# A change to a kernel

A Trainium2 kernel in raw Bass. Each change is traced through the code before it is run; then its result is given, and at the end why.

## The inputs

From the reference program:

~~~python
kernel_name = 'mk_vit_tower_d1_tok_img1024_r4_26cbeb'
~~~

The reference program's inputs, by name, type and shape:

~~~text
x: float32 [32, 3, 112, 112]
L0_tok_W: float32 [256, 768]
L0_tok_b: float32 [256]
L0_attn_w_attn: float32 [256, 768]
L0_attn_w_proj: float32 [256, 256]
L0_attn_lambda_q1: float32 [8]
L0_attn_lambda_q2: float32 [8]
L0_attn_lambda_k1: float32 [8]
L0_attn_lambda_k2: float32 [8]
L0_attn_gamma: float32 [16]
L0_ffn_Wg: float32 [16, 256]
L0_ffn_We_gate: float32 [16, 128, 256]
L0_ffn_We_up: float32 [16, 128, 256]
L0_ffn_We_down: float32 [16, 256, 128]
L0_ffn_Ws_gate: float32 [512, 256]
L0_ffn_Ws_up: float32 [512, 256]
L0_ffn_Ws_down: float32 [256, 512]
L0_ffn_Wsg: float32 [1, 256]
~~~

## The kernel

This version passes the check below. Parts that the changes do not touch are left out, as marked.

~~~python
from contextlib import ExitStack
import concourse.bass as bass
from concourse import mybir
F32 = mybir.dt.float32
F32R = mybir.dt.float32r
BF16 = mybir.dt.bfloat16
I32 = mybir.dt.int32
U32 = mybir.dt.uint32
ALU = mybir.AluOpType
ACT = mybir.ActivationFunctionType
AX = mybir.AxisListType
IMAGES, S, D, PIX = 32, 49, 256, 768
TOK = IMAGES * S
TT = 2 * S
NT = TOK // TT
WTP = 3
KP = PIX // 128
KD = D // 128
HP = 8
VW = 34
VN = 64
SLOT = 64
JT = SLOT + S
IC = JT + 1
NVX = 3
PARTS = 6
QPART = (0, 0, 1, 1, 0, 2)
KPART = (0, 1, 0, 1, 2, 0)
GI = 8
GRP = GI * S
NGRP = TOK // GRP
HALVES = 2 * IMAGES
NQK = 4 * NGRP
FIRST_QK = 6
E, TOPK, HID, SH_HID = 16, 2, 128, 512
BLK = 128
BX = 8
NBLK = (TOK * TOPK + E * (BLK - 1)) // BLK
ROW = D + 1
PADROW = 1 << 20
SH = 8 * S
NSH = TOK // SH
SB = SH_HID // 128
EGU = E * KD * 2 * HID
WE = EGU + E * D
SGU = SB * KD * 2 * HID
WSH = SGU + SB * D
STG = 1024
WSTG = 512
YG = 2
EPS = 1e-5
LAMBDA_INIT = 0.8 - 0.6
BIG = -1e30
C_ID = 0
C_UP = C_ID + 128
C_ONE = C_UP + 128
C_SEL = C_ONE + 128
C_MASK = C_SEL + 128
C_RESET = C_MASK + S
C_IOTA = C_RESET + E * NT
C_BLK = C_IOTA + E
C_TOK = C_BLK + NBLK
C_END = C_TOK + TOPK * NT
# ... lines 64 to 78 left out
def build(nc, xt, wt, tb, wa, wp, gam, lam, wg, we, wsh, cst, out):
    ctx = ExitStack()
    with ctx:
        V, A, T, G, SP = nc.vector, nc.scalar, nc.tensor, nc.gpsimd, nc.sync
        def sem(name):
            return ctx.enter_context(nc.semaphore(name))
        def bc(ap, shape):
            return ap.broadcast_to(shape)
        slots_x = nc.dram_tensor("slots_x", (NBLK * BLK, ROW), F32, kind="Internal").ap()
        picked = nc.dram_tensor("picked", (TOPK * TOK, D), F32, kind="Internal").ap()
# ... lines 89 to 91 left out
            def __init__(self, start, end):
                self.at, self.end = start, end
            def take(self, name, shape, dt=F32):
                size = 2 if dt == BF16 else 4
                for n in shape[1:]:
                    size *= n
                t = nc.alloc_sbuf_tensor_at(name, shape, dt, offset=self.at)
                self.at += (size + 31) // 32 * 32
                assert self.at <= self.end, (name, self.at - self.end)
                return t
# ... lines 102 to 132 left out
        ea = early.take
# ... lines 134 to 169 left out
        rs1 = [ea(f"rs1{n}", [TT, 1]) for n in range(2)]
        parts = ea("parts", [128, 4, 3, GRP], BF16)
        rest = ea("rest", [128, GRP])
        smax = [ea(f"smax{n}", [128, 8]) for n in range(2)]
        Sm = [ea(f"Sm{n}", [128, 4, 2, SLOT]) for n in range(2)]
        fc = Zone(early.at, ceiling)
        xr = [fc.take(f"xr{n}", [128, KP, TT]) for n in range(2)]
        x_h = [fc.take(f"x_h{n}", [128, KP, TT], F32R) for n in range(2)]
        PT = [ea(f"PT{n}", [JT, 4, IC]) for n in range(2)]
        on = ea("on", [128, 2, 8, 16])
        att = [ea(f"att{n}", [128, 2, HP, 16]) for n in range(2)]
        sq = ea("sq", [128, 2 * HP, 16])
        ao = ea("ao", [128, 2, HP, 16])
        aT_h = ea("aT_h", [128, 2, 2, S], F32R)
        aT_l = ea("aT_l", [128, 2, 2, S], F32R)
        assert fc.at <= early.at
        raw = [ea(f"raw{n}", [128, 2, 8, 17]) for n in range(2)]
        rz = [ea(f"rz{n}", [128, 2, 4, 2]) for n in range(2)]
        ms = ea("ms", [128, 2 * HP])
        ms2 = ea("ms2", [128, 2 * HP])
        rr = ea("rr", [128, 2 * HP])
        st2 = ea("st2", [TT, 6])
        mv2 = ea("mv2", [TT, 2])
        ve2 = ea("ve2", [TT, 1])
        rs2 = ea("rs2", [TT, 1])
        h2T = ea("h2T", [128, KD, TT])
        late = Zone(shared.at, ceiling)
        la = late.take
        we_h = la("we_h", [128, EGU], F32R)
        we_raw = Zone(late.at, ceiling).take("we_raw", [128, EGU])
        we_l = la("we_l", [128, EGU], F32R)
        sgl = la("sgl", [128, SH])
        hs = la("hs", [128, SH])
        hs_h = [la(f"hs_h{n}", [128, SB, SH], F32R) for n in range(2)]
        hs_l = [la(f"hs_l{n}", [128, SB, SH], F32R) for n in range(2)]
# ... lines 205 to 237 left out
        bank = [ctx.enter_context(nc.psum_tensor(f"bank{n}", [128, 512], F32)) for n in range(4)]
        pair = ctx.enter_context(nc.psum_tensor("pair", [128, 2, 512], F32))
        bank += [pair[:, n, :] for n in range(2)]
        bank += [ctx.enter_context(nc.psum_tensor(f"bank{n}", [128, 512], F32)) for n in (6, 7)]
# ... lines 242 to 248 left out
        pool_init = sem("pool_init")
# ... lines 250 to 255 left out
        hn_done, hn_turned, hT_hi, hT_lo = sem("hn_done"), sem("hn_turned"), sem("hT_hi"), sem("hT_lo")
        wa_hi, wa_lo, wp_g, wp_hi, wp_lo = sem("wa_hi"), sem("wa_lo"), sem("wp_g"), sem("wp_hi"), sem("wp_lo")
        lam_a, lam_b, lam_c, lam_d, lam_e = (sem(f"lam_{n}") for n in "abcde")
        v_made, v_kept = sem("v_made"), sem("v_kept")
        qk_made, part0, rest1, part1, part2 = (sem(n) for n in ("qk_made", "part0", "rest1", "part1", "part2"))
        q_stacked, k_stacked = ([sem(f"{m}_stacked{n}") for n in range(2)] for m in "qk")
        vx_made = sem("vx_made")
        scored, maxed, centred, turned, exped, weighed = (
            sem(n) for n in ("scored", "maxed", "centred", "turned", "exped", "weighed"))
        raw_kept, rz_done, on_done, att_done = (
            sem(n) for n in ("raw_kept", "rz_done", "on_done", "att_done"))
        sq_done, ms_done, ms2_done, rr_done = (sem(n) for n in ("sq_done", "ms_done", "ms2_done", "rr_done"))
        ao_done, ao_turned, aT_hi, aT_lo, projected = (
            sem(n) for n in ("ao_done", "ao_turned", "aT_hi", "aT_lo", "projected"))
        h2_done, st2_done, mv2_done, ve2_done, rs2_done = (
            sem(n) for n in ("h2_done", "st2_done", "mv2_done", "ve2_done", "rs2_done"))
        hn2_done, hn2_turned, h2T_done, h2T_hi, h2T_lo = (
            sem(n) for n in ("hn2_done", "hn2_turned", "h2T_done", "h2T_hi", "h2T_lo"))
        gated, logit_done = sem("gated"), sem("logit_done")
        topped = sem("topped")
# ... lines 276 to 291 left out
        def need(eng, s, value):
            if isinstance(value, int) and value <= 0:
                return
            eng.wait_ge(s, value)
        NG, NS = EGU // STG, WSH // WSTG
        DOWN_LAG = 5
        NU = NSH * SB
        assert NU == NT and NG * 2 == NU
        def pipeline(eng, steps, count, mod, lead, lag, peel, begin=None):
            def turn(b, q):
                if begin and q == 0:
                    begin(b)
                for ahead, step in steps:
                    if isinstance(b, int) and not 0 <= b + ahead < count:
                        continue
                    step(b + ahead, (q + ahead) % mod)
# ... lines 308 to 314 left out
        def blocks(eng, steps, begin=None):
            pipeline(eng, steps, NBLK, BX, 2, 2, BX, begin)
        def shared_expert(eng, gate_up, down, split=None):
            for u in range(NU + DOWN_LAG):
                if u < NU:
                    gate_up(u // SB, u % SB, u)
                    if split and u % 2 == 0:
                        split(u // 2)
                if u >= DOWN_LAG:
                    down(u - DOWN_LAG)
        QK_STEP = {7: 0, 8: 1, 9: 2, 10: 3, 13: 4, 14: 5}
        def tile_at(u, lag):
            t, r = divmod(u - lag, 4)
            return t if r == 0 and 0 <= t < NT else None
        def image_at(u, lag):
            i, r = divmod(u - lag, 2)
            return i if r == 0 and 0 <= i < IMAGES else None
        def product_at(u, lag):
            n, r = divmod(u - lag + 4 * FIRST_QK, 4)
            return n if r == 0 and FIRST_QK <= n < NQK else None
        LAST = 4 * (NT - 1) + 24
        def images_of(where):
            return where[:, 0:GI * (S + 1)].rearrange("p (a s) -> p a s", a=GI)[:, :, 0:S]
        def stacks(g):
            return 192 * (g // 2 + 1)
# ... lines 340 to 342 left out
            def load_x(i):
                need(sp, x_lo, i - 1)
                need(sp, x_hi, i - 1)
                sp.dma_start(xr[i % 2][:].rearrange("p k t -> p (k t)"), xt[i * 128:(i + 1) * 128, :]).then_inc(x_in[i % 2], 16)
# ... lines 347 to 391 left out
            def load_block(b):
                if b >= BX:
                    sp.wait_ge(b_turned, b - BX + 1)
                    sp.wait_ge(id_kept, b - BX + 1)
                sp.dma_start(bx[b % BX][:], slots_x[b * BLK:(b + 1) * BLK, :]).then_inc(bx_in[b % BX], 16)
# ... lines 397 to 409 left out
                    sp.dma_start(yt[g][:, k], picked[row0:row0 + YG * TT, :].rearrange("(t p) d -> p t d", t=YG)).then_inc(y_in[g], 16)
            for g in range(NT // YG):
                sp.wait_ge(fin_done, YG * (g + 1))
                sp.dma_start(out[g * YG * TT:(g + 1) * YG * TT, :].rearrange("(t p) d -> p t d", t=YG),
                             h[:, g * YG:(g + 1) * YG, :]).then_inc(fin_out, 16)
            sp.wait_ge(fin_out, 16 * NT // YG)
        @block.gpsimd
        def _(pool):
            G.memset(eps_1[:], EPS).then_inc(pool_init, 1)
            G.memset(half_neg[:], -0.5).then_inc(pool_init, 1)
            G.memset(eps_sq[:], 16.0 * EPS).then_inc(pool_init, 1)
            G.memset(pad[:, 0:D], 0.0).then_inc(pool_init, 1)
            G.memset(pad[:].bitcast(U32)[:, D:ROW], PADROW).then_inc(pool_init, 1)
            G.memset(woff[:], 0).then_inc(pool_init, 1)
            for n in range(2):
                G.memset(raw[n][:], 1.0).then_inc(pool_init, 1)
            for n in range(NVX):
                G.memset(vx[n][:], 0.0).then_inc(pool_init, 1)
            for n in range(2):
                G.memset(Sm[n][:, :, :, S:SLOT], BIG).then_inc(pool_init, 1)
            def split_lo(i):
                pool.wait_ge(x_hi, i + 1)
                need(pool, embedded, i - 1)
                G.tensor_tensor(x_l[i % 2][:], xr[i % 2][:], x_h[i % 2][:].bitcast(F32), ALU.subtract).then_inc(x_lo, 1)
            def h_inverse_root(i):
                b = i % 2
                pool.wait_ge(h_aggr, i + 1)
                need(pool, hn_done, i - 1)
                G.tensor_tensor(ve1[b][:], mv1[b][:, 1:2], eps_1[0:TT, :], ALU.add).then_inc(h_var, 1)
                pool.wait_ge(h_var, i + 1)
                G.tensor_tensor(rs1[b][:], ve1[b][:], half_neg[0:TT, 0:1], ALU.pow).then_inc(h_root, 1)
            def part_2(n):
                pool.wait_ge(part1, n + 1)
                G.tensor_tensor(parts[:, n % 4, 2, :], rest[:], parts[:, n % 4, 1, :], ALU.subtract).then_inc(part2, 1)
            def step(i):
                if i == 0:
                    split_lo(0)
                    split_lo(1)
                if i - 1 in QK_STEP:
                    part_2(QK_STEP[i - 1])
                if i + 2 < NT:
                    split_lo(i + 2)
                if i < NT:
                    h_inverse_root(i)
            def normalise(i):
                b = i % 2
                pool.wait_ge(rz_done, i + 1)
                need(pool, att_done, i)
                G.tensor_tensor(on[:].rearrange("p b m d -> p (b m) d"), raw[b][:].rearrange("p b m n -> p (b m) n")[:, :, 0:16],
                                bc(rz[b][:].rearrange("p b m j -> p (b m j)").unsqueeze(2), [128, 2 * HP, 16]), ALU.mult).then_inc(on_done, 1)
            def difference(i):
                pool.wait_ge(on_done, i + 1)
                o4 = on[:].rearrange("p b (m j) d -> p (b m) j d", j=2)
                need(pool, ao_done, i // 2 - 1)
                G.tensor_tensor(att[i // 2 % 2][:, i % 2], o4[:, :, 1, :], o4[:, :, 0, :], ALU.add).then_inc(att_done, 1)
            def att_of(t):
                return att[t % 2][:].rearrange("p i h d -> p (i h) d")
            def squares(t):
                pool.wait_ge(att_done, 2 * t + 2)
                need(pool, ms_done, t)
                G.tensor_tensor(sq[:], att_of(t), att_of(t), ALU.mult).then_inc(sq_done, 1)
            def head_norm(t):
                pool.wait_ge(ms_done, t + 1)
                G.tensor_tensor(ms2[:], ms[:], eps_sq[:], ALU.add).then_inc(ms2_done, 1)
                pool.wait_ge(ms2_done, t + 1)
                need(pool, ao_done, t)
                G.tensor_tensor(rr[:], ms2[:], half_neg[:], ALU.pow).then_inc(rr_done, 1)
                pool.wait_ge(rr_done, t + 1)
                need(pool, ao_turned, t)
                G.tensor_tensor(ao[:].rearrange("p i h d -> p (i h) d"), att_of(t),
                                bc(rr[:].unsqueeze(2), [128, 2 * HP, 16]), ALU.mult).then_inc(ao_done, 1)
            def h2_inverse_root(t):
                pool.wait_ge(mv2_done, t + 1)
                need(pool, hn2_done, t)
                G.tensor_tensor(ve2[:], mv2[:, 1:2], eps_1[0:TT, :], ALU.add).then_inc(ve2_done, 1)
                pool.wait_ge(ve2_done, t + 1)
                G.tensor_tensor(rs2[:], ve2[:], half_neg[0:TT, 0:1], ALU.pow).then_inc(rs2_done, 1)
            def h2_low(t):
                pool.wait_ge(h2T_hi, t + 1)
                tok = slice(t * TT, (t + 1) * TT)
                G.tensor_tensor(hn2T_l[:, :, tok], h2T[:], hn2T_h[:, :, tok].bitcast(F32), ALU.subtract).then_inc(h2T_lo, 1)
            padx = slots_x.rearrange("(n p r) d -> n p r d", p=128, r=5)
            def pad_rows(n):
                G.dma_start(padx[n:n + 1].rearrange("a p r d -> (a p) r d"), pad[:].unsqueeze(1).broadcast_to([128, 5, ROW])).then_inc(padded, 16)
            def slot(u):
                if (i := image_at(u, 4)) is not None:
                    normalise(i)
                    difference(i)
                if (t := tile_at(u, 7)) is not None:
                    squares(t)
                if (t := tile_at(u, 9)) is not None:
                    head_norm(t)
                if (t := tile_at(u, 14)) is not None:
                    h2_inverse_root(t)
                if (t := tile_at(u, 19)) is not None:
                    h2_low(t)
                if (n := product_at(u, 4)) is not None:
                    part_2(n)
                if u % 6 == 5 and u // 6 < NT // 2:
                    pad_rows(u // 6)
                if 54 <= u < 54 + 2 * NS and u % 2 == 0:
                    n = u // 2 - 27
                    pool.wait_ge(wsh_hi, n + 1)
                    cols = slice(n * WSTG, (n + 1) * WSTG)
                    G.tensor_tensor(wsh_l[:, cols], wsh_raw[:, cols], wsh_h[:, cols].bitcast(F32), ALU.subtract).then_inc(wsh_lo, 1)
# ... lines 515 to 533 left out
            def keep_id(b):
                q = b % BX
                pool.wait_ge(bx_in[q], 16 * (b // BX + 1))
                need(pool, by_out[q], 16 * (b // BX))
                G.tensor_copy(bid[q][:], bx[q][:].bitcast(U32)[:, D:ROW]).then_inc(id_kept, 1)
            ID_LEAD = 4
# ... lines 540 to 550 left out
        def _(act):
            A.preload_act_table_set("natural_log_exp_and_others")
            def split_x(i):
                act.wait_ge(x_in[i % 2], 16 * (i // 2) + 16)
                need(act, embedded, i - 1)
                A.activation(x_h[i % 2][:], xr[i % 2][:], ACT.Copy).then_inc(x_hi, 1)
            for n in range(WTP):
                k = slice(n * KP // WTP, (n + 1) * KP // WTP)
                if n == 0:
                    split_x(0)
                act.wait_ge(wt_in[n], 16)
                A.activation(wt_h[:, k], wraw[:].rearrange("p (k n) -> p k n", k=KP)[:, k], ACT.Copy).then_inc(wt_hi, 1)
            def keep_hT(i):
                act.wait_ge(hn_turned, i + 1)
                A.activation(hT_h[:, :, 2 * i:2 * i + 2, 0:S],
                             bank[4 + i % 2][:, 0:KD * TT].rearrange("p (k a s) -> p k a s", k=KD, a=2), ACT.Copy).then_inc(hT_hi, 1)
            def keep_v(i):
                act.wait_ge(v_made, i + 1)
                A.activation(vst[:, i, :], bank[2 + i % 2][:, 0:D], ACT.Copy).then_inc(v_kept, 1)
            def part_0(n, where):
                m, g = n % 4, n // 4
                act.wait_ge(qk_made, n + 1)
                if g:
                    act.wait_ge((q_stacked, k_stacked)[m // 2][(g - 1) % 2], stacks(g - 1))
                A.activation(parts[:, m, 0, :].rearrange("p (a s) -> p a s", a=GI), images_of(where), ACT.Copy, scale=0.125 if m < 2 else 1.0).then_inc(part0, 1)
            def part_1(n):
                act.wait_ge(rest1, n + 1)
                A.activation(parts[:, n % 4, 1, :], rest[:], ACT.Copy).then_inc(part1, 1)
            def vx_block(i):
                r = SLOT * (i % 2)
                act.wait_ge(pads_set, 2 * NVX)
                act.wait_ge(lam_e, 1)
                act.wait_ge(v_kept, i // 2 + 1)
                need(act, weighed, 2 * (i - NVX) + 2)
                for j in range(2):
                    A.activation(vx[i % NVX][SLOT * j:SLOT * j + S, j, 0:HP * VW].rearrange("p (h t n) -> p h t n", h=HP, t=2)[:, :, :, 0:16],
                                 vst[r:r + S, i // 2, :].rearrange("p (h t n) -> p h t n", h=HP, t=2), ACT.Copy,
                                 scale=neglam[r:r + S, 0:1] if j else 1.0).then_inc(vx_made, 1)
            def step(i):
                if 0 <= i - 3 < NT:
# ... lines 591 to 593 left out
                if i == 1:
                    act.wait_ge(wa_in, 16)
                    A.activation(wa_h[:], war[:], ACT.Copy).then_inc(wa_hi, 1)
                if i == 4:
                    act.wait_ge(lam_b, 1)
                    A.activation(laml[:], lam2[:], ACT.Exp).then_inc(lam_c, 1)
                    act.wait_ge(wp_g, 1)
                    A.activation(wp_h[:], wpg[:], ACT.Copy).then_inc(wp_hi, 1)
                if 0 <= i - 4 < NT:
                    keep_v(i - 4)
                if i - 1 in QK_STEP:
                    n = QK_STEP[i - 1]
                    part_0(n, bank[n % 2])
                    part_1(n)
            both_halves = pair[:].rearrange("p b (m n) -> p b m n", n=VN)
            def keep_weighed(i):
                b = i % 2
                act.wait_ge(weighed, 2 * i + 2)
                need(act, on_done, i - 1)
                act.wait_ge(pool_init, 13)
                for jj in range(2):
                    r = slice(SLOT * jj, SLOT if jj == 0 else JT)
                    A.activation(raw[b][r], both_halves[r, :, :, 17 * jj:17 * jj + 17], ACT.Copy).then_inc(raw_kept, 1)
            def exp_half(u):
                b = u % 2
                act.wait_ge(turned, u + 1)
                need(act, weighed, u - 1)
                A.activation(PT[b][:].rearrange("p a t -> p (a t)"), bank[2 + b][0:JT, 0:4 * IC], ACT.Exp).then_inc(exped, 1)
            def slot(u):
                if (i := image_at(u, 4)) is not None:
                    keep_weighed(i)
                if (t := tile_at(u, 20)) is not None:
                    act.wait_ge(gated, t + 1)
                    A.activation(logits[:, t, :], bank[7][0:TT, 0:E + 1], ACT.Copy).then_inc(logit_done, 1)
                if (n := product_at(u, 3)) is not None:
                    part_1(n)
                if (i := image_at(u, -1)) is not None:
                    vx_block(i)
                if 0 <= u - 1 < HALVES:
                    exp_half(u - 1)
                if (n := product_at(u, 1)) is not None:
                    part_0(n, bank[6])
                if (t := tile_at(u, 18)) is not None:
                    act.wait_ge(hn2_turned, t + 1)
                    need(act, h2T_lo, t)
                    need(act, gated, t)
                    A.activation(h2T[:].rearrange("p k t -> p (k t)"), bank[7][:, 0:KD * TT], ACT.Copy).then_inc(h2T_done, 1)
                    act.wait_ge(h2T_done, t + 1)
                    A.activation(hn2T_h[:, :, t * TT:(t + 1) * TT], h2T[:], ACT.Copy).then_inc(h2T_hi, 1)
                if (t := tile_at(u, 11)) is not None:
                    act.wait_ge(ao_turned, t + 1)
                    need(act, projected, t)
                    A.activation(aT_h[:], bank[6][:, 0:256].rearrange("p (i j t) -> p j i t", i=2, j=2)[:, :, :, 0:S],
                                 ACT.Copy).then_inc(aT_hi, 1)
                if 53 <= u < 53 + 2 * NS and u % 2 == 1:
                    n = u // 2 - 26
                    if n == 0:
                        act.wait_ge(wsh_in, 16)
                    A.activation(wsh_h[:, n * WSTG:(n + 1) * WSTG], wsh_raw[:, n * WSTG:(n + 1) * WSTG], ACT.Copy).then_inc(wsh_hi, 1)
            for i in range(NT + 1):
                step(i)
# ... lines 655 to 663 left out
            def split_expert(n):
                act.wait_ge(we_in[n // 2], 16)
                A.activation(we_h[:, n * STG:(n + 1) * STG], we_raw[:, n * STG:(n + 1) * STG], ACT.Copy).then_inc(w_hi, 1)
            def shared_gate_up(c, b, u):
                act.wait_ge(sh_g, u + 1)
                need(act, sh_h, u)
                A.activation(sgl[:], bank[(2 * b) % 4][:, 0:SH], ACT.Silu).then_inc(sh_silu, 1)
                act.wait_ge(sh_h, u + 1)
                need(act, sh_y, 4 * (c - 1))
                A.activation(hs_h[c % 2][:, b, :], hs[:], ACT.Copy).then_inc(sh_hi, 1)
            shared_expert(act, shared_gate_up, lambda t: None, split_expert)
            def block_hi(b, q):
                act.wait_ge(b_turned, b + 1)
                need(act, b_gu, b - 3)
                A.activation(bxT_h[q % 4][:].rearrange("p k t -> p (k t)"), bank[q % 2][:, 0:D], ACT.Copy).then_inc(b_hi, 1)
            def block_silu(b, q):
                par = q % 2
                act.wait_ge(b_gu, b + 1)
                need(act, b_h, b - 1)
                A.activation(bsg[par][:], bank[2 + par][:, 0:HID], ACT.Silu).then_inc(b_silu, 1)
            def block_hT(b, q):
                par = q % 2
                act.wait_ge(b_hturned, b + 1)
                need(act, b_y, b - 1)
                A.activation(bhT[par][:], bank[4 + par][:, 0:BLK], ACT.Copy).then_inc(b_hT, 1)
            blocks(act, [(2, block_hi), (0, block_silu), (-1, block_hT)])
        @block.vector
        def _(dve):
            def h_of(i):
                return h[:, i:i + 1, :].rearrange("p a n -> p (a n)")
            for t_ in (hT_h, hT_l):
                V.memset(t_[:].bitcast(F32).rearrange("p k a s -> p (k a) s")[:, :, S:SLOT], 0.0).then_inc(init_done, 1)
            dve.wait_ge(pool_init, 13)
            for n in range(NVX):
                for j in range(2):
                    v = vx[n][SLOT * j:SLOT * j + S, j, 0:HP * VW].rearrange("p (h t n) -> p h t n", h=HP, t=2)
                    V.memset(v[:, :, :, 16], 1.0).then_inc(pads_set, 1)
            for n in range(WTP):
                k = slice(n * KP // WTP, (n + 1) * KP // WTP)
                dve.wait_ge(wt_hi, n + 1)
                V.tensor_tensor(wt_l[:, k], wraw[:].rearrange("p (k n) -> p k n", k=KP)[:, k],
                                wt_h[:, k].bitcast(F32), ALU.subtract).then_inc(wt_lo, 1)
            def setup(i):
                if i == 1:
                    dve.wait_ge(small_in, 64)
                    V.tensor_tensor(lamt[:], lam_sb[:, 0:2, :], lam_sb[:, 2:4, :], ALU.mult).then_inc(lam_a, 1)
                    dve.wait_ge(lam_a, 1)
                    V.tensor_reduce(lam2[:], lamt[:], AX.X, ALU.add).then_inc(lam_b, 1)
# ... lines 712 to 714 left out
                if i == 3:
                    dve.wait_ge(wp_in, 16)
                    V.tensor_scalar(wpg[:], wpr[:], gam_sb[:], 4.0 * (1.0 - LAMBDA_INIT), ALU.mult, ALU.mult).then_inc(wp_g, 1)
                if i == 5:
                    dve.wait_ge(lam_c, 1)
# ... lines 720 to 724 left out
                if i == 6:
                    dve.wait_ge(cst_in, 16)
                    V.tensor_copy(sel_bf[:], cs[:, C_SEL:C_SEL + 128]).then_inc(init_done, 1)
                    V.tensor_copy(mask_bf[:], bc(cs[:, C_MASK:C_MASK + S].unsqueeze(1), [128, 8, S])).then_inc(init_done, 1)
                if i == 7:
                    V.tensor_copy(one_bf[:], cs[:, C_ONE:C_ONE + 128]).then_inc(init_done, 1)
# ... lines 731 to 734 left out
            def embed_out(i):
                b = i % 2
                dve.wait_ge(small_in, 64)
                dve.wait_ge(embedded, i + 1)
                V.tensor_tensor(h_of(i), bank[6 + b][0:TT, 0:D], bias[:], ALU.add).then_inc(h_done, 1)
                dve.wait_ge(h_done, i + 1)
                V.bn_stats(st1[b][:], h_of(i)).then_inc(h_stats, 1)
                dve.wait_ge(h_stats, i + 1)
                V.bn_aggr(mv1[b][:], st1[b][:]).then_inc(h_aggr, 1)
            def norm(i):
                b = i % 2
                dve.wait_ge(h_root, i + 1)
                need(dve, hn_turned, i - 1)
                V.tensor_scalar(hn[b][:], h_of(i), mv1[b][:, 0:1], rs1[b][:], ALU.subtract, ALU.mult).then_inc(hn_done, 1)
            def keep_lo(i):
                dve.wait_ge(hT_hi, i + 1)
                two = slice(2 * i, 2 * i + 2)
                V.tensor_tensor(hT_l[:, :, two, 0:S], bank[4 + i % 2][:, 0:KD * TT].rearrange("p (k a s) -> p k a s", k=KD, a=2),
                                hT_h[:, :, two, 0:S].bitcast(F32), ALU.subtract).then_inc(hT_lo, 1)
            def qk_rest(n, where):
                dve.wait_ge(part0, n + 1)
                need(dve, part2, n)
                V.scalar_tensor_tensor(rest[:].rearrange("p (a s) -> p a s", a=GI), images_of(where), 0.125 if n % 4 < 2 else 1.0,
                                       parts[:, n % 4, 0, :].rearrange("p (a s) -> p a s", a=GI),
                                       ALU.mult, ALU.subtract).then_inc(rest1, 1)
            def step(i):
                if 0 <= i - 3 < NT:
                    keep_lo(i - 3)
                if 0 <= i - 1 < NT:
                    norm(i - 1)
                if i - 1 in QK_STEP:
                    n = QK_STEP[i - 1]
                    qk_rest(n, bank[n % 2])
                if i < NT:
                    embed_out(i)
                setup(i)
            def score_of(u):
                return bank[u % 2][:, 0:8 * S].rearrange("p (m s) -> p m s", m=8)
            def row_max(u):
                dve.wait_ge(scored, u + 1)
                V.tensor_reduce(smax[u % 2][:], score_of(u), AX.X, ALU.max).then_inc(maxed, 1)
            def centre(u):
                b = u % 2
                dve.wait_ge(maxed, u + 1)
                need(dve, turned, u - 1)
                dve.wait_ge(pool_init, 13)
                V.tensor_tensor(Sm[b][:].rearrange("p m j s -> p (m j) s")[:, :, 0:S], score_of(u),
                                bc(smax[b][:].unsqueeze(2), [128, 8, S]), ALU.subtract).then_inc(centred, 1)
            def top2(i):
                dve.wait_ge(logit_done, i + 1)
                V.max(mx8[:, i, :], logits[:, i, 0:E]).then_inc(topped, 1)
                dve.wait_ge(topped, 2 * i + 1)
                V.max_index(ix8[:, i, :], mx8[:, i, :], logits[:, i, 0:E]).then_inc(topped, 1)
            def slot(u):
                if u < HALVES:
                    row_max(u)
                if (t := tile_at(u, 12)) is not None:
                    dve.wait_ge(aT_hi, t + 1)
                    need(dve, projected, t)
                    V.tensor_tensor(aT_l[:], bank[6][:, 0:256].rearrange("p (i j t) -> p j i t", i=2, j=2)[:, :, :, 0:S],
                                    aT_h[:].bitcast(F32), ALU.subtract).then_inc(aT_lo, 1)
                if (t := tile_at(u, 13)) is not None:
                    dve.wait_ge(projected, t + 1)
                    V.tensor_tensor(h_of(t), bank[7][0:TT, 0:D], h_of(t), ALU.add).then_inc(h2_done, 1)
                if (n := product_at(u, 2)) is not None:
                    qk_rest(n, bank[6])
                if (t := tile_at(u, 15)) is not None:
                    dve.wait_ge(rs2_done, t + 1)
                    V.tensor_scalar(hn2x[:, t, 0:D], h_of(t), mv2[:, 0:1], rs2[:], ALU.subtract, ALU.mult).then_inc(hn2_done, 1)
                if u < HALVES:
                    centre(u)
                if (t := tile_at(u, 13)) is not None:
                    dve.wait_ge(h2_done, t + 1)
                    V.bn_stats(st2[:], h_of(t)).then_inc(st2_done, 1)
                    dve.wait_ge(st2_done, t + 1)
                    V.bn_aggr(mv2[:], st2[:]).then_inc(mv2_done, 1)
                if (i := image_at(u, 4)) is not None:
                    dve.wait_ge(raw_kept, 2 * i + 2)
                    need(dve, on_done, i - 1)
                    V.reciprocal(rz[i % 2][:].rearrange("p b m j -> p b (m j)"), raw[i % 2][:, :, :, 16]).then_inc(rz_done, 1)
                if (t := tile_at(u, 8)) is not None:
                    dve.wait_ge(sq_done, t + 1)
                    need(dve, ms2_done, t)
                    V.tensor_reduce(ms[:], sq[:], AX.X, ALU.add).then_inc(ms_done, 1)
                if (t := tile_at(u, 23)) is not None:
                    top2(t)
            for i in range(NT + 1):
                step(i)
            slot(0)
# ... lines 824 to 829 left out
            def link(ins):
                done[0] += 1
                ins.then_inc(routing, 1)
                dve.wait_ge(routing, done[0])
# ... lines 834 to 841 left out
            link(V.reciprocal(w1[:], ed1[:]))
            V.tensor_tensor(w2[:], w1[:], ed[:], ALU.mult).then_inc(weights_known, 1)
            link(V.tensor_scalar(ez1[:], ez[:], 1.0, None, ALU.add))
            V.reciprocal(sig[:], ez1[:]).then_inc(weights_known, 1)
            dve.wait_ge(counted, 1)
            tot = bank[7][0:TT, 0:E * NT]
# ... lines 848 to 864 left out
            nq = NBLK // BX
            V.tensor_scalar(woff[:, 0:nq, 0:BX], eid[:], float(KD * 2 * HID), None, ALU.mult).then_inc(eids_known, 1)
            V.tensor_scalar(woff[:, 1:nq + 1, BX:BX + 2], eid[:, :, BX - 2:BX], float(D), None, ALU.mult).then_inc(eids_known, 1)
            V.tensor_scalar(woff[:, 0:nq, BX + 2:2 * BX], eid[:, :, 0:BX - 2], float(D), None, ALU.mult).then_inc(eids_known, 1)
            def split_expert(n):
                dve.wait_ge(w_hi, n + 1)
                V.tensor_tensor(we_l[:, n * STG:(n + 1) * STG], we_raw[:, n * STG:(n + 1) * STG], we_h[:, n * STG:(n + 1) * STG].bitcast(F32),
                                ALU.subtract).then_inc(w_lo, 1)
            dve.wait_ge(weights_known, 2)
            dve.wait_ge(padded, 16 * NT // 2)
            def shared_gate_up(c, b, u):
                dve.wait_ge(sh_silu, u + 1)
                dve.wait_ge(sh_u, u + 1)
                need(dve, sh_hi, u)
                need(dve, sh_lo, u)
                V.tensor_tensor(hs[:], sgl[:], bank[(2 * b + 1) % 4][:, 0:SH], ALU.mult).then_inc(sh_h, 1)
                dve.wait_ge(sh_hi, u + 1)
                need(dve, sh_y, 4 * (c - 1))
                V.tensor_tensor(hs_l[c % 2][:, b, :], hs[:], hs_h[c % 2][:, b, :].bitcast(F32), ALU.subtract).then_inc(sh_lo, 1)
            def shared_down(t):
                dve.wait_ge(sh_y, t + 1)
                V.scalar_tensor_tensor(h_of(t), bank[4 + t % 2][0:TT, 0:D], sig[:, t:t + 1], h_of(t),
                                       ALU.mult, ALU.add).then_inc(sh_acc, 1)
            shared_expert(dve, shared_gate_up, shared_down, split_expert)
            def block_lo(b, q):
                dve.wait_ge(b_hi, b + 1)
                V.tensor_tensor(bxT_l[q % 4][:].rearrange("p k t -> p (k t)"), bank[q % 2][:, 0:D],
                                bxT_h[q % 4][:].rearrange("p k t -> p (k t)").bitcast(F32), ALU.subtract).then_inc(b_lo, 1)
            def block_h(b, q):
                par = q % 2
                dve.wait_ge(b_silu, b + 1)
                need(dve, b_hturned, b - 1)
                V.tensor_tensor(bh[par][:], bsg[par][:], bank[2 + par][:, HID:2 * HID], ALU.mult).then_inc(b_h, 1)
            def block_keep(b, q):
                dve.wait_ge(b_y, b + 1)
                need(dve, by_out[q], 2 * b - 2 * q)
                V.tensor_copy(by[q][:], bank[6 + q % 2][:, 0:D]).then_inc(b_ykept, 1)
            blocks(dve, [(2, block_lo), (0, block_h), (-2, block_keep)])
            dve.wait_ge(sh_acc, NT)
            for t in range(NT):
                g, q = t // YG, t % YG
                dve.wait_ge(y_in[g], 32)
                V.scalar_tensor_tensor(h_of(t), yt[g][:, 0, q, :], w1[:, t:t + 1], h_of(t), ALU.mult, ALU.add).then_inc(part_sum, 1)
                dve.wait_ge(part_sum, t + 1)
                V.scalar_tensor_tensor(h_of(t), yt[g][:, 1, q, :], w2[:, t:t + 1], h_of(t), ALU.mult, ALU.add).then_inc(fin_done, 1)
        @block.tensor
        def _(pe):
            def product(out, pairs):
                n = 3 * len(pairs)
                for m, (lh, ll, rh, rl) in enumerate(pairs):
                    for q, (a, b) in enumerate(((lh, rh), (lh, rl), (ll, rh))):
                        last = T.matmul(out, a, b, start=(3 * m + q == 0), stop=(3 * m + q == n - 1))
                return last
            def embed(i):
                b = i % 2
                pe.wait_ge(x_lo, i + 1)
                need(pe, h_done, i - 1)
                for k in range(KP):
                    if i == 0 and k % (KP // WTP) == 0:
                        pe.wait_ge(wt_lo, k // (KP // WTP) + 1)
                    xh, xl, wh, wl = x_h[b][:, k, :], x_l[b][:, k, :], wt_h[:, k, :], wt_l[:, k, :]
                    for q, (lhs, rhs) in enumerate(((xh, wh), (xh, wl), (xl, wh))):
                        last = T.matmul(bank[6 + b][0:TT, 0:D], lhs, rhs, start=(k == 0 and q == 0), stop=(k == KP - 1 and q == 2))
                last.then_inc(embedded, 1)
            def turn_hn(i):
                b = i % 2
                pe.wait_ge(cst_in, 16)
                pe.wait_ge(hn_done, i + 1)
                need(pe, hT_lo, i - 1)
                for k in range(KD):
                    last = T.transpose(bank[4 + b][:, k * TT:(k + 1) * TT], hn[b][:, k * 128:(k + 1) * 128], ident[0:TT, 0:TT])
                last.then_inc(hn_turned, 1)
            def values(i):
                def tokens(t, k):
                    return t[:, k, 2 * i:2 * i + 2, :].rearrange("p a s -> p (a s)")
                pe.wait_ge(wa_lo, 1)
                pe.wait_ge(init_done, 2)
                pe.wait_ge(hT_lo, i + 1)
                need(pe, v_kept, i - 1)
                product(bank[2 + i % 2][:, 0:D], [(tokens(hT_h, k), tokens(hT_l, k), wa_h[:, k, 2 * D:], wa_l[:, k, 2 * D:])
                                                  for k in range(KD)]).then_inc(v_made, 1)
            def qk(n, where):
                g, m = divmod(n, 4)
                tok = slice(g * GI, (g + 1) * GI)
                w = slice(m * 128, (m + 1) * 128)
                pe.wait_ge(wa_lo, 1)
                pe.wait_ge(hT_lo, min(4 * (g + 1), NT))
                need(pe, rest1, n - 1)
                product(where[:, 0:GI * (S + 1)], [(wa_h[:, k, w], wa_l[:, k, w], hT_h[:, k, tok, 0:S + 1], hT_l[:, k, tok, 0:S + 1])
                                          for k in range(KD)]).then_inc(qk_made, 1)
            def step(i):
                if i < NT:
                    embed(i)
                if 0 <= i - 2 < NT:
                    turn_hn(i - 2)
                if 0 <= i - 3 < NT:
                    values(i - 3)
                if i in QK_STEP:
                    qk(QK_STEP[i], bank[QK_STEP[i] % 2])
# ... lines 964 to 978 left out
            def turn(u):
                b = u % 2
                pe.wait_ge(centred, u + 1)
                pe.wait_ge(v_kept, NT)
                need(pe, exped, u - 1)
                for m in range(4):
                    last = T.transpose(bank[2 + b][0:JT, m * IC:(m + 1) * IC], Sm[b][0:IC, m].rearrange("p j s -> p (j s)")[:, 0:JT], ident[0:IC, 0:IC])
                last.then_inc(turned, 1)
            def weigh(u):
                b, i = u % 2, u // 2
                pe.wait_ge(exped, u + 1)
                pe.wait_ge(vx_made, 2 * i + 2)
                need(pe, raw_kept, 2 * i)
                for m in range(4):
                    h0 = (4 * b + m) * VW
                    last = T.matmul(bank[4 + b][0:JT, m * 2 * VN:(m + 1) * 2 * VN].rearrange("p (j n) -> p j n", j=2), PT[b][:, m, 0:JT],
                                    vx[i % NVX][:, :, h0:h0 + VN], start=True, stop=True)
                last.then_inc(weighed, 1)
            def slot(u):
                if u < HALVES:
                    scores(u)
                if 0 <= u - 1 < HALVES:
                    turn(u - 1)
                if (n := product_at(u, 1)) is not None:
                    pe.wait_ge(h_done, NT)
                    need(pe, aT_lo, (u - 9) // 4)
                    qk(n, bank[6])
                if (t := tile_at(u, 18)) is not None:
                    pe.wait_ge(hn2_done, t + 1)
                    pe.wait_ge(h2_done, min((u - 10) // 4, NT))
                    need(pe, logit_done, t)
                    for k in range(KD):
                        end = T.transpose(bank[7][:, k * TT:(k + 1) * TT], hn2x[:, t, k * 128:(k + 1) * 128], ident[0:TT, 0:TT])
                    end.then_inc(hn2_turned, 1)
                if (t := tile_at(u, 11)) is not None:
                    pe.wait_ge(ao_done, t + 1)
                    pe.wait_ge(rest1, min((u + 25) // 4, NQK))
                    need(pe, aT_lo, t)
                    for i in range(2):
                        end = T.transpose(bank[6][:, i * 128:(i + 1) * 128], ao[:, i, :, :].rearrange("p h d -> p (h d)"), ident)
                    end.then_inc(ao_turned, 1)
                if (t := tile_at(u, 19)) is not None:
                    pe.wait_ge(h2T_done, t + 1)
                    for k in range(KD):
                        end = T.matmul(bank[7][0:TT, 0:E + 1], h2T[:, k, :], wg_sb[:, k, :], start=(k == 0), stop=(k == KD - 1))
                    end.then_inc(gated, 1)
                if 0 <= u - 2 < HALVES:
                    weigh(u - 2)
                if (t := tile_at(u, 12)) is not None:
                    pe.wait_ge(wp_lo, 1)
                    pe.wait_ge(aT_lo, t + 1)
                    need(pe, logit_done, min((u - 16) // 4, NT))
                    product(bank[7][0:TT, 0:D], [(aT_h[:, j].rearrange("p i t -> p (i t)"), aT_l[:, j].rearrange("p i t -> p (i t)"), wp_h[:, j, :], wp_l[:, j, :])
                                                 for j in range(2)]).then_inc(projected, 1)
                if u in SHARED_AT:
                    shared_product(*SHARED_AT[u])
            SHARED_AT = {66: (0, 0), 67: (0, 1), 69: (1, 0), 70: (1, 1)}
# ... lines 1036 to 1060 left out
            def shared_gate_up(c, b, u):
                if u >= 2:
                    shared_product(u, 0)
                    shared_product(u, 1)
            def shared_down(t):
                c, tt = divmod(t, SB)
                rows = slice(tt * TT, (tt + 1) * TT)
                pe.wait_ge(sh_lo, SB * c + SB)
                need(pe, sh_acc, t - 1)
                product(bank[4 + t % 2][0:TT, 0:D], [(hs_h[c % 2][:, b, rows], hs_l[c % 2][:, b, rows],
                                                      wsh_h[:, SGU + b * D:SGU + (b + 1) * D], wsh_l[:, SGU + b * D:SGU + (b + 1) * D])
                                                     for b in range(SB)]).then_inc(sh_y, 1)
# ... lines 1073 to 1079 left out
            def block_turn(b, q):
                par = q % 2
                pe.wait_ge(bx_in[q], 2 * b + 16 - 2 * q)
                need(pe, b_lo, b - 1)
                for k in range(KD):
                    last = T.transpose(bank[par][:, k * BLK:(k + 1) * BLK], bx[q][:, k * 128:(k + 1) * 128], ident)
                last.then_inc(b_turned, 1)
            offsets = [T.alloc_register(f"offset{n}") for n in range(2 * BX)]
            at = [None] * (2 * BX)
            def expert_weights(b):
                T.load(offsets, woff[:].rearrange("p a n -> p (a n)")[0:1, bass.ds(2 * b, 2 * BX)])
                for n in range(2 * BX):
                    low, high = (0, (E - 1) * KD * 2 * HID) if n < BX else (0, (E - 1) * D)
                    at[n] = T.snap(offsets[n], min_val=low, max_val=high)
            def block_gu(b, q):
                par = q % 2
                e = at[q]
                pe.wait_ge(b_lo, b + 1)
                need(pe, b_h, b - 1)
                product(bank[2 + par][:, 0:2 * HID], [(bxT_h[q % 4][:, k, :], bxT_l[q % 4][:, k, :],
                                                       we_h[:, bass.ds(e + k * 2 * HID, 2 * HID)],
                                                       we_l[:, bass.ds(e + k * 2 * HID, 2 * HID)])
                                                      for k in range(KD)]).then_inc(b_gu, 1)
            def block_hturn(b, q):
                par = q % 2
                pe.wait_ge(b_h, b + 1)
                need(pe, b_hT, b - 1)
                if isinstance(b, int) and b < 2:
                    pe.wait_ge(sh_acc, NT - 1 + b)
                T.transpose(bank[4 + par][:, 0:BLK], bh[par][:], ident).then_inc(b_hturned, 1)
            def block_down(b, q):
                par = q % 2
                e = at[BX + (q + 2) % BX]
                pe.wait_ge(b_hT, b + 1)
                need(pe, b_ykept, b - 1)
                T.matmul(bank[6 + par][:, 0:D], bhT[par][:], we_d[:, bass.ds(e, D)], start=True, stop=True).then_inc(b_y, 1)
            blocks(pe, [(2, block_turn), (0, block_gu), (-1, block_hturn), (-2, block_down)], begin=expert_weights)
def kernel(**inputs):
# ... lines 1118 to 1122 left out
    P_, G_ = 16, 7
# ... lines 1124 to 1129 left out
    def gate_up(w):
        return w.reshape(w.shape[0], 2 * HID, KD, 128).transpose(3, 0, 2, 1).reshape(128, -1)
    arrays = {
# ... lines 1133 to 1137 left out
        "gam": np.tile(a["L0_attn_gamma"], HP).reshape(128, 1),
# ... lines 1139 to 1146 left out
    aps = [nc.dram_tensor(k, v.shape, mb.dt.from_np(v.dtype), kind="ExternalInput").ap() for k, v in arrays.items()]
    aps.append(nc.dram_tensor("out", (TOK, D), F32, kind="ExternalOutput").ap())
# ... lines 1149 to 1152 left out
~~~

## The check

Each version is built for the chip and then run in the instruction-level simulator with its race detector on. The run must end, and the outputs must be finite and agree with the reference within bounds. A version can fail by a data race, a semaphore race, a deadlock, NaN or inf, wrong values, a read of memory that it has not written, or a refusal by the build. The simulator fills memory that was never written with NaN and refuses most reads of bytes that still belong to an earlier tile. The race detector takes semaphore waits and drains, with what follows from them, as order. Queue order serves between TensorE's matmuls and transposes, except in the row-tile case below; on another engine it does not order a compute instruction's write after an earlier compute instruction's read, whatever the distance. It also counts as data races, when nothing orders them, two engines on one PSUM bank and 32-partition quadrant, reads included; two matmuls from different row tiles of one tiling mode into one bank and quadrant; and two Pool instructions in which different Q7 cores both read or both write the same 16 partitions, the cores being counted from each operand's start partition. A wait on an engine's compute instruction covers its earlier compute instructions. Most reads of SBUF or PSUM bytes last written under another tensor's name are refused, padding included.

## Change 1, to the kernel above

~~~diff
--- before.py
+++ after.py
@@ -183,7 +183,6 @@
         aT_h = ea("aT_h", [128, 2, 2, S], F32R)
         aT_l = ea("aT_l", [128, 2, 2, S], F32R)
         assert fc.at <= early.at
-        raw = [ea(f"raw{n}", [128, 2, 8, 17]) for n in range(2)]
         rz = [ea(f"rz{n}", [128, 2, 4, 2]) for n in range(2)]
         ms = ea("ms", [128, 2 * HP])
         ms2 = ea("ms2", [128, 2 * HP])
@@ -262,8 +261,7 @@
         vx_made = sem("vx_made")
         scored, maxed, centred, turned, exped, weighed = (
             sem(n) for n in ("scored", "maxed", "centred", "turned", "exped", "weighed"))
-        raw_kept, rz_done, on_done, att_done = (
-            sem(n) for n in ("raw_kept", "rz_done", "on_done", "att_done"))
+        rz_done, on_done, att_done = (sem(n) for n in ("rz_done", "on_done", "att_done"))
         sq_done, ms_done, ms2_done, rr_done = (sem(n) for n in ("sq_done", "ms_done", "ms2_done", "rr_done"))
         ao_done, ao_turned, aT_hi, aT_lo, projected = (
             sem(n) for n in ("ao_done", "ao_turned", "aT_hi", "aT_lo", "projected"))
@@ -421,8 +419,6 @@
             G.memset(pad[:, 0:D], 0.0).then_inc(pool_init, 1)
             G.memset(pad[:].bitcast(U32)[:, D:ROW], PADROW).then_inc(pool_init, 1)
             G.memset(woff[:], 0).then_inc(pool_init, 1)
-            for n in range(2):
-                G.memset(raw[n][:], 1.0).then_inc(pool_init, 1)
             for n in range(NVX):
                 G.memset(vx[n][:], 0.0).then_inc(pool_init, 1)
             for n in range(2):
@@ -451,14 +447,8 @@
                     split_lo(i + 2)
                 if i < NT:
                     h_inverse_root(i)
-            def normalise(i):
-                b = i % 2
-                pool.wait_ge(rz_done, i + 1)
-                need(pool, att_done, i)
-                G.tensor_tensor(on[:].rearrange("p b m d -> p (b m) d"), raw[b][:].rearrange("p b m n -> p (b m) n")[:, :, 0:16],
-                                bc(rz[b][:].rearrange("p b m j -> p (b m j)").unsqueeze(2), [128, 2 * HP, 16]), ALU.mult).then_inc(on_done, 1)
             def difference(i):
-                pool.wait_ge(on_done, i + 1)
+                pool.wait_ge(on_done, 2 * i + 2)
                 o4 = on[:].rearrange("p b (m j) d -> p (b m) j d", j=2)
                 need(pool, ao_done, i // 2 - 1)
                 G.tensor_tensor(att[i // 2 % 2][:, i % 2], o4[:, :, 1, :], o4[:, :, 0, :], ALU.add).then_inc(att_done, 1)
@@ -493,7 +483,6 @@
                 G.dma_start(padx[n:n + 1].rearrange("a p r d -> (a p) r d"), pad[:].unsqueeze(1).broadcast_to([128, 5, ROW])).then_inc(padded, 16)
             def slot(u):
                 if (i := image_at(u, 4)) is not None:
-                    normalise(i)
                     difference(i)
                 if (t := tile_at(u, 7)) is not None:
                     squares(t)
@@ -605,23 +594,12 @@
                     n = QK_STEP[i - 1]
                     part_0(n, bank[n % 2])
                     part_1(n)
-            both_halves = pair[:].rearrange("p b (m n) -> p b m n", n=VN)
-            def keep_weighed(i):
-                b = i % 2
-                act.wait_ge(weighed, 2 * i + 2)
-                need(act, on_done, i - 1)
-                act.wait_ge(pool_init, 13)
-                for jj in range(2):
-                    r = slice(SLOT * jj, SLOT if jj == 0 else JT)
-                    A.activation(raw[b][r], both_halves[r, :, :, 17 * jj:17 * jj + 17], ACT.Copy).then_inc(raw_kept, 1)
             def exp_half(u):
                 b = u % 2
                 act.wait_ge(turned, u + 1)
                 need(act, weighed, u - 1)
                 A.activation(PT[b][:].rearrange("p a t -> p (a t)"), bank[2 + b][0:JT, 0:4 * IC], ACT.Exp).then_inc(exped, 1)
             def slot(u):
-                if (i := image_at(u, 4)) is not None:
-                    keep_weighed(i)
                 if (t := tile_at(u, 20)) is not None:
                     act.wait_ge(gated, t + 1)
                     A.activation(logits[:, t, :], bank[7][0:TT, 0:E + 1], ACT.Copy).then_inc(logit_done, 1)
@@ -693,7 +671,7 @@
                 return h[:, i:i + 1, :].rearrange("p a n -> p (a n)")
             for t_ in (hT_h, hT_l):
                 V.memset(t_[:].bitcast(F32).rearrange("p k a s -> p (k a) s")[:, :, S:SLOT], 0.0).then_inc(init_done, 1)
-            dve.wait_ge(pool_init, 13)
+            dve.wait_ge(pool_init, 11)
             for n in range(NVX):
                 for j in range(2):
                     v = vx[n][SLOT * j:SLOT * j + S, j, 0:HP * VW].rearrange("p (h t n) -> p h t n", h=HP, t=2)
@@ -777,9 +755,20 @@
                 b = u % 2
                 dve.wait_ge(maxed, u + 1)
                 need(dve, turned, u - 1)
-                dve.wait_ge(pool_init, 13)
+                dve.wait_ge(pool_init, 11)
                 V.tensor_tensor(Sm[b][:].rearrange("p m j s -> p (m j) s")[:, :, 0:S], score_of(u),
                                 bc(smax[b][:].unsqueeze(2), [128, 8, S]), ALU.subtract).then_inc(centred, 1)
+            both_halves = pair[:].rearrange("p b (m n) -> p b m n", n=VN)
+            def normalise(i):
+                z = rz[i % 2][:].rearrange("p b m j -> p b (m j)")
+                dve.wait_ge(weighed, 2 * i + 2)
+                V.reciprocal(z[0:JT], both_halves[0:JT, :, :, 16]).then_inc(rz_done, 1)
+                dve.wait_ge(rz_done, i + 1)
+                need(dve, att_done, i)
+                for jj in range(2):
+                    r = slice(SLOT * jj, SLOT if jj == 0 else JT)
+                    V.tensor_tensor(on[r], both_halves[r, :, :, 17 * jj:17 * jj + 16],
+                                    bc(z[r].unsqueeze(3), [r.stop - r.start, 2, 8, 16]), ALU.mult).then_inc(on_done, 1)
             def top2(i):
                 dve.wait_ge(logit_done, i + 1)
                 V.max(mx8[:, i, :], logits[:, i, 0:E]).then_inc(topped, 1)
@@ -809,9 +798,7 @@
                     dve.wait_ge(st2_done, t + 1)
                     V.bn_aggr(mv2[:], st2[:]).then_inc(mv2_done, 1)
                 if (i := image_at(u, 4)) is not None:
-                    dve.wait_ge(raw_kept, 2 * i + 2)
-                    need(dve, on_done, i - 1)
-                    V.reciprocal(rz[i % 2][:].rearrange("p b m j -> p b (m j)"), raw[i % 2][:, :, :, 16]).then_inc(rz_done, 1)
+                    normalise(i)
                 if (t := tile_at(u, 8)) is not None:
                     dve.wait_ge(sq_done, t + 1)
                     need(dve, ms2_done, t)
@@ -988,7 +975,7 @@
                 b, i = u % 2, u // 2
                 pe.wait_ge(exped, u + 1)
                 pe.wait_ge(vx_made, 2 * i + 2)
-                need(pe, raw_kept, 2 * i)
+                need(pe, on_done, 2 * i)
                 for m in range(4):
                     h0 = (4 * b + m) * VW
                     last = T.matmul(bank[4 + b][0:JT, m * 2 * VN:(m + 1) * 2 * VN].rearrange("p (j n) -> p j n", j=2), PT[b][:, m, 0:JT],
~~~

### Trace

1. Hunks in order.
 - Allocation: `raw` is dropped, so `rz`, `ms` and the later early tensors move down.
 - Semaphores: `raw_kept` is dropped.
 - Pool init: two `G.memset(raw[n][:], 1.0)` are dropped.
 - Pool: `normalise` is dropped; `difference(i)` waits `on_done` at 2i+2 instead of i+1; `slot` loses the call.
 - Activation: `keep_weighed` and its call are dropped, with its waits on `weighed`, `on_done` and `pool_init`.
 - Vector: both `pool_init` waits go from 13 to 11. A new `normalise(i)` reads `pair` (banks 4 and 5), writes `rz` and `on`, and increments `rz_done` once and `on_done` twice.
 - Tensor: `weigh` waits `on_done` at 2i instead of `raw_kept`.

2. Pool init count. The increments left are `eps_1`, `half_neg`, `eps_sq`, two on `pad`, and `woff` (6), then `vx` (3) and `Sm` (2). That makes 11. Before, with `raw`, it was 13. Both waits in the vector code say 11, and the only activation wait on 13 went with `keep_weighed`. No printed wait on 13 remains.

3. Shapes of the reciprocal. `z` is `rz[i % 2]` as [128, 2, 8]; `z[0:JT]` is [113, 2, 8]. `both_halves` is `pair` with 512 = 8 x 64, so `both_halves[0:JT, :, :, 16]` is [113, 2, 8]. One PSUM input, fp32, SBUF output: legal for the vector engine.

4. Denominator column. The old copy took columns `17 * jj : 17 * jj + 17`, so rows 64 to 112 used column 33 as denominator. The new code uses column 16 for all rows. Are these different values? The ones come from `V.memset(v[:, :, :, 16], 1.0)` with t = 0 and 1, which sets offsets 16 and 33 of each 34-wide head in the same partitions `SLOT * j : SLOT * j + S` and the same j. `vx_block` only rewrites offsets 0:16 of each t. Both columns therefore sum the same `PT[b][:, m, p]` against the same ones, and give the same number. The values agree.

5. Shapes of the multiplies. For jj = 0, r = 0:64, the input is columns 0:16, [64, 2, 8, 16]; for jj = 1, r = 64:113, it is columns 17:33, [49, 2, 8, 16]. `z[r].unsqueeze(3)` broadcasts to [64 or 49, 2, 8, 16], and `on[r]` has the same shape. Starts are partitions 0 and 64. One tensor input lies in PSUM and one in SBUF, so the limit of one PSUM tensor input, which the Trainium skill's page "PSUM — Partial Sum Buffer" gives, is kept.

6. Order around `pair`. For image 0, `weigh(0)` and `weigh(1)` run at slots 2 and 3 with `on_done` at value 0, skipped by `need`. The vector code at slot 4 waits `weighed` 2. `weigh(2)` at slot 4 waits `on_done` 2, reached when both multiplies of image 0 have ended, and these follow `rz_done` 1, so the reciprocal has ended as well. Middle trip, i = 15: `weigh(30)` waits 30, the total after image 14. Last, i = 31: `weigh(62)` waits 62, and the vector code at slot 66 waits `weighed` 64. No bank 4 or 5 overlap arises between the two engines. The later user `shared_down` waits `sh_lo`, which the vector engine posts after its last `normalise`.

7. `rz` and `on` reuse. Reciprocal i writes `rz[i % 2]`, last read by the multiplies of i-2. Before it, `normalise(i-1)` waited `att_done` i-1, which `difference(i-2)` posts after waiting `on_done` 2i-2. The read is over. The multiply reads `rz` after `dve.wait_ge(rz_done, i + 1)`. The write of `on` waits `att_done` i, so `difference(i-1)` has read it. Each edge is backed by a semaphore.

8. Deadlock? For image i the chain is `weighed` 2i+2, `rz_done` i+1, `on_done` 2i+2, `att_done` i+1, then the next `normalise`. `centre` stands before `normalise` in the vector slot, so the scores for the tensor engine's next `turn` do not wait on it. `difference(i)` also needs `ao_done` i//2 - 1, which earlier tiles post. No cycle forms.

9. Removed activation waits. `exp_half` has its own `need(act, weighed, u - 1)`, and `vx_block` has `pads_set` and its own `weighed` wait. `pads_set` follows the vector wait on `pool_init`. Nothing on the activation queue leaned on `keep_weighed`.

10. Which partitions of `on` are written? The old `normalise` wrote `on[:]`, all 128 partitions, from `raw[b]`, whose rows 113 to 127 held the 1.0 of the removed memset, as `keep_weighed` covered only 0:64 and 64:113. The reciprocal also covered all 128 rows. The new multiplies write `on[0:64]` and `on[64:113]`. No write of `on[113:128]` remains in the printed code, and none was needed before, since the whole tile used to be written. The eleven `pool_init` increments are all accounted for, so none of them hides one.

11. Who reads them? `difference` takes `o4 = on[:].rearrange(...)` and adds `o4[:, :, 1, :]` and `o4[:, :, 0, :]` over all 128 partitions into `att`. The first trip, `difference(0)` at slot 4, waits `on_done` 2 and then reads rows 113 to 127.

12. What lies there? `fc = Zone(early.at, ceiling)` starts where `PT` starts. `PT[n]` takes 4 x 114 x 4 = 1824 bytes, two take 3648, so `on` spans 3648 to 4672. `xr0` is 6 x 98 x 4 = 2352, padded to 2368, and `xr1` spans 2368 to 4720. All 1024 bytes of `on` lie inside `xr1`, which `load_x` fills over 128 partitions. Rows 113 to 127 at those bytes were last written under the name `xr1`, and the check refuses such a read. They hold finite pixels rather than NaN; the refusal of the stale read is what shows.

13. Would it matter further on? `att` feeds `squares`, `head_norm` and the transpose of `ao` at slot 11, all over 128 rows, later than `difference(0)`. The read at slot 4 comes first.

14. Weighing. Counts, bank order, values on rows 0 to 112 and operand shapes all hold. The one fault is that `difference` reads partitions 113 to 127 of `on`, which nothing writes any more and which still carry `xr1`'s bytes. It happens on every schedule, at the first image. The forecast is a refused read of another tensor's data.

Verdict before the run: it reads memory that it has not written, or goes out of bounds (chance of passing: 4 in 100).

### Result

The version read memory that it had not written, or went out of bounds.

~~~text
RuntimeError: Attempt to read data for sbuf tensor on_127 (id: 84) accessed memory that's potentially conflicting with
  - xr1_122 (line 98, 
~~~

## Trying a fix

Steps 10 to 12 found this: `on_127` (id 84) is `on`, and `xr1_122`, made at line 98 in `take`, is `xr1`, under its unwritten rows 113 to 127. The message is cut after line 98. One ordered write of those rows before the first `difference` is needed.

~~~diff
--- before.py
+++ after.py
@@ -763,4 +763,6 @@
                 z = rz[i % 2][:].rearrange("p b m j -> p b (m j)")
                 dve.wait_ge(weighed, 2 * i + 2)
+                if i == 0:
+                    V.memset(on[96:128], 0.0)
                 V.reciprocal(z[0:JT], both_halves[0:JT, :, :, 16]).then_inc(rz_done, 1)
                 dve.wait_ge(rz_done, i + 1)
~~~

`embed_out(15)` waited `embedded` 16, behind the last reads of `xr1`. The wait on `rz_done` 1 covers the earlier memset, so the multiplies may rewrite rows 96 to 112, and `on_done` 2 carries the order to `difference`. No count or space changes. Zeros in the tail stay finite through `head_norm`. The remaining risk is an ordering in left-out lines that leaned on `keep_weighed` or on the old addresses; it is moderate. Chance of passing: 79 in 100.

The patched version passed the check.

The run bears out that the unwritten rows were the fault, and it showed no race between the memset and the multiplies; it did not test whether the wait on `rz_done` is needed for that. It was not run on a chip. The patch cures the fault: `on` is defined on all 128 partitions before `difference(0)`, at the price of one memset, and the change stays whole. Limiting the readers from `difference` to the transpose to `JT` rows would be another place to mend; no run tested that. The doubt about left-out lines did not show.

## Why change 1 failed

The deciding rule is the stated check against reading bytes last written under another tensor's name. Before the change, the Pool `normalise` wrote all 128 partitions of `on`. Its source `raw` was allocated after the `fc` assert, outside the overlap, and its padding rows came from `G.memset(raw[n][:], 1.0)`.

On a chip the stale rows would likely be harmless (not run). They are finite pixels, the Pool steps work per partition, the transpose turns rows into columns, and `[:, :, :, 0:S]` drops columns 113 to 127.

The trace in hindsight. Steps 10 to 12 decided it, and they hold. Recounted from the start of `fc`, 2 x 1824 = 3648, 3648 + 1024 = 4672 and 2368 + 2352 = 4720, as do the 11 `pool_init` increments and the `on_done` values 2, 30 and 62. The result settles the point in step 12, that the stale name shows before any NaN. Steps 6 to 8 on order and deadlock were not settled by the failing run; the patched version keeps those lines and passes. Step 9 speaks for the whole activation queue, part of which is left out; the passing run showed no fault there. The trace named no second fault, and none appeared.

To carry over. When a change replaces a full-tile write by writes to partition slices, compare the partitions each later reader takes with those still written, and see which earlier tensor shares the bytes. A removed memset on a source tile may have been what filled the padding rows.
